# A change to a kernel

A Trainium2 kernel in raw Bass. Each change is traced through the code before it is run; then its result is given, and at the end why.

## The inputs

From the reference program:

~~~python
kernel_name = 'mk_decoder_preln_d1_seqx_r2_042e71'
~~~

The reference program's inputs, by name, type and shape:

~~~text
x: float32 [2, 2048, 512]
ctx_1024: float32 [2, 77, 512]
mask_BxS2_bk0: bool [2, 77]
L0_attn_Wq: float32 [512, 512]
L0_attn_bq: float32 [512]
L0_attn_Wk: float32 [512, 512]
L0_attn_bk: float32 [512]
L0_attn_Wv: float32 [512, 512]
L0_attn_bv: float32 [512]
L0_xattn_Wq: float32 [512, 32]
L0_xattn_bq: float32 [32]
L0_xattn_Wk: float32 [512, 32]
L0_xattn_bk: float32 [32]
L0_xattn_Wv: float32 [512, 32]
L0_xattn_bv: float32 [32]
L0_xattn_Wout: float32 [512, 512]
L0_xattn_bout: float32 [512]
L0_ffn_Wg: float32 [8, 512]
L0_ffn_W1: float32 [8, 512, 2048]
L0_ffn_W2: float32 [8, 1024, 512]
~~~

## The kernel

This version passes the check below. Parts that the changes do not touch are left out, as marked.

~~~python
from contextlib import ExitStack
import concourse.bass as bass
from concourse import mybir
F32 = mybir.dt.float32
F32R = mybir.dt.float32r
BF16 = mybir.dt.bfloat16
U32 = mybir.dt.uint32
I32 = mybir.dt.int32
U8 = mybir.dt.uint8
ALU = mybir.AluOpType
ACT = mybir.ActivationFunctionType
AX = mybir.AxisListType
P = 128
D = 512
KC = D // P
NB, S = 2, 2048
N = NB * S
GT = 512
NG = S // GT
TI = GT // P
H, HD = 8, 64
PAIRS = H // 2
HW = HD + 1
PW = 2 * HW
CK, XH = 77, 32
BR = 33
PADW = 96
EX, TOPK, INNER = 8, 2, 1024
CAP = int(N * TOPK * 1.25 / EX)
ET = CAP // P
FJ = INNER // P
W1P, W2P = FJ, FJ // 2
WP = W1P + W2P
STG = 4
CHUNKS = [4, 4, 2]
QA = NG - 2
JOBS = [2 * TI if g < QA else TI for g in range(NG)]
FIRST = [sum(JOBS[:g]) for g in range(NG)]
JA, JT = sum(JOBS), NG * 2 * TI
JB = JT - JA
POS = TI * PADW
SLOTS = EX * CAP
PHANTOM = CAP
TRASH = SLOTS + PHANTOM
TABLE = TRASH + N * TOPK
LN_EPS, Z_EPS, SIG_EPS = 1e-5, 1e-6, 1e-8
DVE_B, POOL_B = 123, 19
def decoder(nc, x, wq, wk, wv, bq, bk, bv, ctxT, xwqT, xbq, xwk, xbk, xwv4, xbv4, wout, bout,
            mask, wg, w1, w2, out):
    x3d = nc.dram_tensor("x3_rows", (N + P, D), F32, kind="Internal").ap()
    table = nc.dram_tensor("slot_table", (TABLE, 2), U32, kind="Internal").ap()
    base = 16512
    front_at, ffn_at, keep_at = [0], [0], [0]
    def place(name, shape, dt, cursor):
        size = 2 if dt == BF16 else 1 if dt == U8 else 4
        for n in shape[1:]:
            size *= n
        t = nc.alloc_sbuf_tensor_at(name, list(shape), dt, offset=base + cursor[0])
        cursor[0] += (size + 31) // 32 * 32
        return t
    def keep(name, shape, dt=F32):
        return place(name, shape, dt, keep_at)
    ident = keep("ident", [P, P])
    tri = keep("tri", [P, P], BF16)
    onesb = keep("onesb", [P, P], BF16)
    ones = keep("ones", [P, P])
    ones_r = keep("ones_r", [BR, P], F32R)
    bq_c = keep("bq_c", [P, KC])
    bq_neg = keep("bq_neg", [P, KC])
    bk_rows = keep("bk_rows", [BR, D])
    bk_parts = keep("bk_parts", [BR, D], F32R)
    bv_row = keep("bv_row", [1, D])
    ksum_row = keep("ksum_row", [1, D])
    wqk = keep("wqk", [P, KC, NB * PADW])
    wgp = keep("wgp", [P, KC, PADW])
    sbias = keep("sbias", [P, NB, CK])
    maskf = keep("maskf", [P, NB, CK])
    kv = keep("kv", [P, PAIRS, PW])
    half_neg = keep("half_neg", [P, TI])
    half_pos = keep("half_pos", [P, TI])
    iota8 = keep("iota8", [P, EX])
    iota8i = keep("iota8i", [P, EX], I32)
    tok = keep("tok", [P, TI, TOPK])
    toki = keep("toki", [P, TI, TOPK], I32)
    trash = keep("trash", [P, TI, TOPK])
    trashi = keep("trashi", [P, TI, TOPK], I32)
    carry = keep("carry", [P, EX])
    st, mv = ([keep(f"{n}{q}", [P, TI, w]) for q in range(2)] for n, w in (("st", 6), ("mv", 2)))
    var_e, rstd, neg_mean, shift = ([keep(f"{n}{q}", [P, TI]) for q in range(2)]
# ... lines 90 to 126 left out
    def fr(name, shape, dt=F32):
        return place(name, shape, dt, front_at)
    wq_hi, wq_lo, wk_hi, wk_lo = (fr(n, [P, KC, D], F32R) for n in ("wq_hi", "wq_lo", "wk_hi", "wk_lo"))
    x_in = fr("x_in", [P, TI, D])
    xn = fr("xn", [P, TI, D])
# ... lines 132 to 158 left out
    def alias(name, shape, dt, at):
        return place(name, shape, dt, [at])
# ... lines 161 to 170 left out
    wout_sb = place("wout_sb", [P, KC, D], F32, s_at)
# ... lines 172 to 179 left out
    bout_sb = place("bout_sb", [1, D], F32, s_at)
    mask_sb = place("mask_sb", [P, NB * CK], U8, s_at)
    wg_sb = place("wg_sb", [P, KC, EX], F32, s_at)
# ... lines 183 to 186 left out
    def ff(name, shape, dt=F32):
        return place(name, shape, dt, ffn_at)
# ... lines 189 to 202 left out
    with ExitStack() as ctx:
        pg = ctx.enter_context(nc.psum_tensor("pg", [P, 4, 512], F32))
        pt = [ctx.enter_context(nc.psum_tensor(f"pt{i}", [P, 512], F32)) for i in range(2)]
        pj = [ctx.enter_context(nc.psum_tensor(f"pj{i}", [P, 512], F32)) for i in range(2)]
        def sem(name):
            return ctx.enter_context(nc.semaphore(name))
        s_xattn_in = sem("xattn_weights_loaded")
        s_wout_in = sem("wout_mask_wg_loaded")
        s_wk_in = sem("wk_loaded")
        s_wq_in = sem("wq_loaded")
# ... lines 213 to 219 left out
        s_xset = sem("xattn_psum_ready")
        s_xev = sem("xattn_copied")
        s_vpev = sem("vp_copied")
        s_init = sem("dram_initialised")
# ... lines 224 to 258 left out
        s_s = sem("scores_psum_ready")
        s_sev = sem("scores_copied")
        s_s2 = sem("score_stats_ready")
        s_sig = sem("sigma_ready")
# ... lines 263 to 267 left out
        s_lgp = sem("logits_psum_ready")
        s_lgev = sem("logits_copied")
        s_gd = sem("gate_diff_ready")
        s_ge = sem("gate_exp_ready")
        s_hot = sem("onehot_ready")
        s_pos = sem("positions_psum_ready")
        s_posev = sem("positions_copied")
        s_dest = sem("slots_ready")
        s_scat = sem("slots_written")
        s_st = sem("x2_x3_stored")
        s_meta = sem("meta_ready")
        s_wst = [sem(f"w_piece_loaded{i}") for i in range(STG)]
        s_w_hi = sem("w_hi_ready")
        s_w_lo = sem("w_lo_ready")
        s_etab = sem("expert_table_loaded")
        s_etc = sem("expert_table_copied")
        s_xg = sem("rows_gathered")
        s_xet = sem("xe_psum_ready")
        s_xehi = sem("xe_hi_ready")
        s_xelo = sem("xe_lo_ready")
        s_h = sem("h_psum_ready")
        s_gl = sem("gelu_ready")
        s_hp = sem("gelu_gate_ready")
        s_hghi = sem("hg_hi_ready")
        s_hglo = sem("hg_lo_ready")
        s_y = sem("expert_out_psum_ready")
        s_yev = sem("expert_out_scaled")
        s_add = sem("rows_added")
        x_g = x.rearrange("(b g i p) d -> b g p i d", b=NB, g=NG, i=TI, p=P)
        out_g = out[0:N, :].rearrange("(b g i p) d -> b g p i d", b=NB, g=NG, i=TI, p=P)
        x3_g = x3d[0:N, :].rearrange("(b g i p) d -> b g p i d", b=NB, g=NG, i=TI, p=P)
        table_t = table[0:TRASH, :].rearrange("(t p) w -> p t w", p=P)
        XATTN_LOADS, WOUT_LOADS, WK_LOADS, WQ_LOADS, WV_LOADS = 7, 4, 3, 2, 2
        def batch_of(view, b):
            return view[bass.ds(b, 1)].rearrange("o g p i d -> (o g) p i d")
        block = ctx.enter_context(nc.Block())
        def wait(engine, semaphore, value):
            engine.wait_ge(semaphore, value)
        def wait_alone(engine, semaphore, value):
            if not isinstance(value, int):
                engine.to_reg(value)
            engine.wait_ge(s_const, 2)
            engine.wait_ge(semaphore, value)
        @block.sync
        def _(sp):
            xattn = ((ctx_sb[:], ctxT), (xwk_sb[:], xwk), (xwv_sb[:], xwv4), (xbk_sb[:], xbk),
                     (xbv_sb[:], xbv4), (xwqT_sb[:], xwqT), (xbq_sb[:], xbq))
            for dst, src in xattn:
                sp.dma_start(dst, src).then_inc(s_xattn_in, 16)
            sp.dma_start(x_in[:], x_g[0, 0]).then_inc(s_xin, 16)
            for dst, src in ((wk_raw[:], wk.rearrange("(k p) n -> p k n", p=P)),
                             (bk_rows[0:1, :], bk), (bk_rows[BR - 1:BR, :], bk)):
                sp.dma_start(dst, src).then_inc(s_wk_in, 16)
            for dst, src in ((wq_raw[:], wq.rearrange("(k p) n -> p k n", p=P)), (bq_c[:], bq)):
                sp.dma_start(dst, src).then_inc(s_wq_in, 16)
            for dst, src in ((wout_sb[:], wout.rearrange("(k p) n -> p k n", p=P)), (bout_sb[:], bout),
                             (wg_sb[:], wg), (mask_sb[:], mask.partition_broadcast(P))):
                sp.dma_start(dst, src).then_inc(s_wout_in, 16)
            for dst, src in ((wv_sb[:], wv.rearrange("(k p) n -> p k n", p=P)), (bv_row[:], bv)):
                sp.dma_start(dst, src).then_inc(s_wv_in, 16)
            sp.wait_ge(s_const, 1)
            sp.dma_start(table_t, tabinit[:].bitcast(U32)).then_inc(s_init, 16)
            sp.wait_ge(s_vpev, NB)
            sp.wait_ge(s_xev, 3)
            sp.wait_ge(s_init, 16)
            with sp.Fori(0, NB) as b:
                x_b = batch_of(x_g, b)
                out_b, x3_b = batch_of(out_g, b), batch_of(x3_g, b)
                for g in range(1, NG):
                    sp.wait_ge(s_xn, b * NG + g)
                    sp.dma_start(x_in[:], x_b[g]).then_inc(s_xin, 16)
                for g in range(2):
                    sp.dma_start(xr[g][:], x_b[g]).then_inc(s_xr, 16)
                    wait_alone(sp, s_xr, b * 16 * NG + 16 * (g + 1))
                wait_alone(sp, s_xn, b * NG + NG)
                with sp.If(b < NB - 1):
                    sp.dma_start(x_in[:], x_g[NB - 1, 0]).then_inc(s_xin, 16)
                sp.wait_ge(s_kv, b + 1)
                sp.dma_start(xr[2][:], x_b[2]).then_inc(s_xr, 16)
                wait_alone(sp, s_xr, b * 16 * NG + 48)
                for g in range(NG):
                    sp.wait_ge(s_x2t, (b * NG + g + 1) * TI)
                    sp.dma_start(out_b[g], xr[g % 3][:]).then_inc(s_st, 16)
                    sp.wait_ge(s_xn3, (b * NG + g + 1) * TI)
                    sp.dma_start(x3_b[g], xn3[:]).then_inc(s_st, 16)
                    wait_alone(sp, s_st, b * 32 * NG + 32 * (g + 1))
                    if g + 3 < NG:
                        sp.dma_start(xr[g % 3][:], x_b[g + 3]).then_inc(s_xr, 16)
            def piece(e, s):
                if s < W1P:
                    return w1[e, s]
                return w2[e].rearrange("(q f p) n -> q p f n", q=W2P, p=P)[s - W1P]
            def dst(s):
                t = stage[s % STG]
                return t[:] if s < W1P else t[:].rearrange("p (f n) -> p f n", f=2)
            sp.wait_ge(s_kv, NB)
            for s in range(WP):
                if s == W1P:
                    sp.wait_ge(s_scat, 16 + 16 * TI * TOPK * NB * NG)
                    sp.dma_start(etab_next[:], table_t[:, 0:ET]).then_inc(s_etab, 16)
                if s >= STG:
                    sp.wait_ge(s_w_lo, s - STG + 1)
                sp.dma_start(dst(s), piece(0, s)).then_inc(s_wst[s % STG], 16)
            with sp.Fori(1, EX) as e:
                sp.wait_ge(s_etc, e)
                sp.dma_start(etab_next[:], table_t[:, bass.ds(e * ET, ET)]).then_inc(s_etab, 16)
                for s in range(WP):
                    sp.wait_ge(s_w_lo, e * WP + s - STG + 1)
                    if s < W1P:
                        src = w1[bass.ds(e, 1), s].rearrange("o p n -> (o p) n")
                    else:
                        src = w2[bass.ds(e, 1)].rearrange("o (q f p) n -> (o q) p f n",
                                                          q=W2P, p=P)[s - W1P]
                    sp.dma_start(dst(s), src).then_inc(s_wst[s % STG], 16)
            sp.wait_ge(s_etc, EX)
            sp.dma_start(etab_next[:], table_t[:, EX * ET:(EX + 1) * ET]).then_inc(s_etab, 16)
# ... lines 384 to 386 left out
        def _(pool):
            p = nc.gpsimd
            n = [0]
            def step(ins):
                n[0] += 1
                ins.then_inc(s_pself, 1)
                pool.wait_ge(s_pself, n[0])
# ... lines 394 to 404 left out
            p.memset(wqk[:], 0.0)
            p.memset(wgp[:], 0.0)
            p.memset(half_neg[:], -0.5)
            p.memset(half_pos[:], 0.5)
            p.memset(carry[:], 0.0)
            p.memset(zero8[:], 0.0)
            p.memset(metaf[:], 0.0)
            p.iota(iota8i[:], pattern=[[1, EX]], base=0, channel_multiplier=0)
            p.iota(toki[:], pattern=[[P, TI], [0, TOPK]], base=0, channel_multiplier=1)
            p.iota(trashi[:], pattern=[[TOPK * P, TI], [P, TOPK]], base=TRASH,
                   channel_multiplier=1).then_inc(s_const, 1)
            pool.wait_ge(s_const, 1)
            p.dma_start(x3d[N:N + P, :], zrow[:]).then_inc(s_scat, 16)
            p.dma_start(out[N:N + P, :], zrow[:]).then_inc(s_add, 16)
            def first_rstd(b):
                wait_alone(pool, s_stat, b * 2 * NG + 1)
                p.tensor_scalar(var_e[0][:], mv[0][:, :, 1], LN_EPS, None, ALU.add).then_inc(s_pfirst, 1)
                wait_alone(pool, s_pfirst, b + 1)
                p.tensor_tensor(rstd[0][:], var_e[0][:], half_neg[:], ALU.pow).then_inc(s_rstd, 1)
# ... lines 424 to 427 left out
            with pool.Fori(0, NB) as b:
                n[0] = 0
                def link(ins):
                    n[0] += 1
                    ins.then_inc(s_pool, 1)
                    wait_alone(pool, s_pool, b * POOL_B + n[0])
                ns = [0]
                def inverse_std(q):
                    link(p.tensor_scalar(var_e[q][:], mv[q][:, :, 1], LN_EPS, None, ALU.add))
                    return p.tensor_tensor(rstd[q][:], var_e[q][:], half_neg[:], ALU.pow)
                def shift_of(q):
                    return p.tensor_tensor(shift[q][:], neg_mean[q][:], rstd[q][:], ALU.mult)
                def rsqrt_var():
                    ns[0] += 1
                    wait_alone(pool, s_stat, b * 2 * NG + ns[0])
                    inverse_std(0).then_inc(s_rstd, 1)
                def norm2():
                    ns[0] += 1
                    wait_alone(pool, s_stat, b * 2 * NG + ns[0])
                    p.tensor_scalar(neg_mean[0][:], mv[0][:, :, 0], -1.0, None, ALU.mult)
                    link(inverse_std(0))
                    shift_of(0).then_inc(s_rstd, 1)
                def norm3(g):
                    wait_alone(pool, s_stat2, b * NG + g + 1)
                    if g:
                        wait_alone(pool, s_xn3, (b * NG + g) * TI)
                    p.tensor_scalar(neg_mean[1][:], mv[1][:, :, 0], -1.0, None, ALU.mult)
                    link(inverse_std(1))
                    shift_of(1).then_inc(s_rstd2, 1)
                def k_sums(g, tiles):
                    for i in tiles:
                        wait_alone(pool, s_fm, b * JA + FIRST[g] + i + 1)
                        if g == 0 and i == 0:
                            ins = p.tensor_copy(k_sum[:], kf[i % 2][:])
                        else:
                            wait_alone(pool, s_ks, b * NG * TI + g * TI + i)
                            ins = p.tensor_tensor(k_sum[:], k_sum[:], kf[i % 2][:], ALU.add)
                        ins.then_inc(s_ks, 1)
                def late_q(jobs):
                    for s in jobs:
                        wait_alone(pool, s_feat, b * JT + JA + s + 1)
                        p.tensor_tensor(qT[QA + s // KC][:, s % KC, :], fe[s % 2][:], frl[s % 2][:],
                                        ALU.add).then_inc(s_fmq, 1)
                def sigma(g):
                    wait_alone(pool, s_s2, b * NG + g + 1)
                    p.tensor_tensor(sig[:, :, 1], sig[:, :, 0], half_pos[:], ALU.pow).then_inc(s_sig, 1)
                def scatter(g):
                    wait_alone(pool, s_dest, b * NG + g + 1)
                    for c in range(TI * TOPK):
                        p.indirect_dma_start(
                            out=table, out_offset=bass.IndirectOffsetOnAxis(ap=dest[:, c:c + 1], axis=0),
                            in_=pack[:, c, :], in_offset=None).then_inc(s_scat, 16)
                ns[0] = 1
                for g in range(NG):
# ... lines 482 to 505 left out
            def gather(src_tab, t0, tiles):
                for i in range(tiles):
                    p.indirect_dma_start(
                        out=xg[:, i, :], out_offset=None, in_=x3d,
                        in_offset=bass.IndirectOffsetOnAxis(ap=src_tab[:, t0 + i, 0:1], axis=0)
                    ).then_inc(s_xg, 16)
# ... lines 512 to 514 left out
            with pool.Fori(0, EX) as e:
# ... lines 516 to 521 left out
                def ahead(c, tiles, from_next):
                    wait_alone(pool, s_xet, tb + 4 * c + CHUNKS[c])
                    if from_next:
                        wait_alone(pool, s_etab, 16 * (e + 2))
                        gather(etab_next, 0, tiles)
                    else:
                        gather(etab, 4 * (c + 1), tiles)
                def add_rows(c):
                    for i in range(CHUNKS[c]):
                        t = 4 * c + i
                        wait_alone(pool, s_yev, tb + t + 2)
                        wait_alone(pool, s_add, 16 + 16 * (tb + t))
                        p.indirect_dma_start(
                            out=out, out_offset=bass.IndirectOffsetOnAxis(ap=etab[:, t, 0:1], axis=0),
                            in_=ost[i % 2][:], in_offset=None, compute_op=ALU.add).then_inc(s_add, 16)
                with pool.If(count > 4 * P):
                    ahead(0, CHUNKS[1], False)
# ... lines 539 to 551 left out
        def _(act):
# ... lines 553 to 556 left out
            act.wait_ge(s_wk_in, 16 * WK_LOADS)
            a.activation(wk_hi[:], wk_raw[:], ACT.Copy).then_inc(s_whi, 1)
            act.wait_ge(s_bk, 1)
            a.activation(bk_parts[0:1, :], bk_rows[0:1, :], ACT.Copy)
# ... lines 561 to 566 left out
            with act.Fori(0, NB) as b:
                def turned_hi(g):
                    for k in range(KC):
                        act.wait_ge(s_t, b * NG * KC + g * KC + k + 1)
                        a.activation(xT[g][0][:, k, :], pt[k % 2][:], ACT.Copy).then_inc(s_thi, 1)
                def exp_relu(i, bias):
                    a.activation(fe[i][:], pj[i][:], ACT.Exp, bias=bias)
                    a.activation(frl[i][:], pj[i][:], ACT.Relu, bias=bias).then_inc(s_feat, 1)
                def job(g, j):
                    act.wait_ge(s_proj, b * JT + FIRST[g] + j + 1)
                    if g or j >= 2:
                        act.wait_ge(s_fm, b * JA + FIRST[g] + j - 1)
                    exp_relu(j % 2, 0.0 if j < TI else bq_c[:, j - TI:j - TI + 1])
                def late_q(jobs):
                    for s in jobs:
                        act.wait_ge(s_proj, b * JT + JA + s + 1)
                        if s >= 2:
                            act.wait_ge(s_fmq, b * JB + s - 1)
                        i, c = s % 2, slice(s % KC, s % KC + 1)
                        a.activation(fe[i][:], pj[i][:], ACT.Relu, bias=bq_neg[:, c], scale=-1.0
                                     ).then_inc(s_relu, 1)
                        a.activation(frl[i][:], pj[i][:], ACT.Relu, bias=bq_c[:, c])
                        act.wait_ge(s_relu, b * JB + s + 1)
                        a.activation(fe[i][:], fe[i][:], ACT.Exp, scale=-1.0).then_inc(s_feat, 1)
                def khi(g, i):
                    act.wait_ge(s_fm, b * JA + FIRST[g] + i + 1)
                    a.activation(k_hi[:, i, :], kf[i % 2][:], ACT.Copy).then_inc(s_khi, 1)
# ... lines 594 to 607 left out
                act.wait_ge(s_krow, b + 1)
                a.activation(ksum_row[:], pj[0][0:1, :], ACT.Copy).then_inc(s_krev, 1)
                nt = [0]
                BT = (2 * TI + 1) * NG
                def turned(dst):
                    bank = pt[nt[0] % 2]
                    nt[0] += 1
                    act.wait_ge(s_bt, b * BT + nt[0])
                    a.activation(dst, bank[0:dst.shape[0]].rearrange("p (k t) -> p k t", t=P) if len(dst.shape) == 3
                                 else bank[0:dst.shape[0], :], ACT.Copy).then_inc(s_btev, 1)
                def normalise(dst, src, q, done, dstT):
                    for i in range(TI + 1):
                        if i < TI:
                            a.activation(dst[:, i, :], src[:, i, :], ACT.Identity, bias=shift[q][:, i:i + 1],
                                         scale=rstd[q][:, i:i + 1]).then_inc(done, 1)
                        if i >= 1:
                            turned(dstT[:, :, (i - 1) * P:i * P])
# ... lines 625 to 648 left out
            def w_dst(s):
                return (w1_hi[:, s].rearrange("p k n -> p (k n)") if s < W1P else
                        w2_hi[:, 2 * (s - W1P):2 * (s - W1P) + 2].rearrange("p f n -> p (f n)"))
            def split(e, s, final=None):
                act.wait_ge(s_wst[s % STG], e * (16 * WP // STG) + 16 * (s // STG + 1))
                if final is not None:
                    act.wait_ge(s_h, final * FJ + s + 1)
                a.activation(w_dst(s), stage[s % STG][:], ACT.Copy).then_inc(s_w_hi, 1)
            def evac_x(first, tiles):
                for i in tiles:
                    act.wait_ge(s_xet, first + i + 1)
                    a.activation(xe_hi[:, :, i * P:(i + 1) * P],
                                 pt[i % 2][:].rearrange("p (k t) -> p k t", k=KC), ACT.Copy).then_inc(s_xehi, 1)
# ... lines 662 to 716 left out
        def _(pe):
            def three(o, lh, ll, rh, rl, start, stop):
                nc.tensor.matmul(o, lh, rh, start=start, stop=False)
                nc.tensor.matmul(o, lh, rl, start=False, stop=False)
                return nc.tensor.matmul(o, ll, rh, start=False, stop=stop)
# ... lines 722 to 729 left out
            ins.then_inc(s_xset, 1)
            pe.wait_ge(s_xev, 1)
            for m in range(KC):
                mm(pt[m // 3][:, m % 3 * NB * CK:(m % 3 + 1) * NB * CK], xwqT_sb[:, m * P:(m + 1) * P], kT[:],
                   start=True, stop=True)
            mm(pt[1][:, NB * CK:2 * NB * CK], bq_b[:], kT[:], start=True, stop=True).then_inc(s_xset, 1)
            pe.wait_ge(s_wout_in, 16 * WOUT_LOADS)
            for b in range(NB):
                for r in range(KC):
                    mm(pg[0:CK, b, :], vT[:, b * CK:(b + 1) * CK], wout_sb[:, r, :], start=r == 0, stop=False)
                mm(pg[0:CK, b, :], ones[0:1, 0:CK], bout_sb[:], start=False, stop=True).then_inc(s_xset, 1)
            pe.wait_ge(s_xev, 3)
            pe.wait_ge(s_vpev, NB)
            pe.wait_ge(s_wlo, 3)
            pe.wait_ge(s_whi, 3)
            with pe.Fori(0, NB) as b:
                def turn(g, chunks):
                    pe.wait_ge(s_xn, b * NG + g + 1)
                    for k in chunks:
                        if g or k >= 2:
                            pe.wait_ge(s_tlo, b * NG * KC + g * KC + k - 1)
                        for i in range(TI):
                            ins = nc.tensor.transpose(pt[k % 2][:, i * P:(i + 1) * P],
                                                      xn[:, i, k * P:(k + 1) * P], ident[:])
                        ins.then_inc(s_t, 1)
                def q_job(o, m, x_hi, x_lo):
                    for k in range(KC):
                        ins = three(o, wq_hi[:, k, m], wq_lo[:, k, m], x_hi[:, k, :], x_lo[:, k, :],
                                    k == 0, k == KC - 1)
                    ins.then_inc(s_proj, 1)
                def project(g):
                    x_hi, x_lo = xT[g]
                    for j in range(JOBS[g]):
                        if j == 0:
                            pe.wait_ge(s_tlo, b * NG * KC + (g + 1) * KC)
                        if g or j >= 2:
                            pe.wait_ge(s_feat, b * JT + FIRST[g] + j - 1)
                        o = pj[j % 2][:]
                        if j < TI:
                            tk = slice(j * P, (j + 1) * P)
                            mm(o, ones_r[:], bk_parts[:], start=True, stop=False)
                            for k in range(KC):
                                ins = three(o, x_hi[:, k, tk], x_lo[:, k, tk], wk_hi[:, k, :], wk_lo[:, k, :],
                                            False, k == KC - 1)
                            ins.then_inc(s_proj, 1)
                        else:
                            q_job(o, slice((j - TI) * P, (j - TI + 1) * P), x_hi, x_lo)
                def late_q(jobs):
                    for s in jobs:
                        if s >= 2:
                            pe.wait_ge(s_feat, b * JT + JA + s - 1)
                        q_job(pj[s % 2][:], slice(s % KC * P, (s % KC + 1) * P), *xT[QA + s // KC])
                def gram(g, tiles):
                    pe.wait_ge(s_xnlo, b * NG + g + 1)
                    for i in tiles:
                        pe.wait_ge(s_klo, b * NG * TI + g * TI + i + 1)
                        for c in range(KC):
                            m = slice(c * P, (c + 1) * P)
                            ins = three(pg[:, c, :], xn_hi[:, i, m], xn_lo[:, i, m], k_hi[:, i, :], k_lo[:, i, :],
                                        g == 0 and i == 0, g == NG - 1 and i == TI - 1)
                    return ins
# ... lines 791 to 801 left out
                pe.wait_ge(s_feat, b * JT + JA)
                mm(pj[0][0:1, :], ones[:, 0:1], k_sum[:], start=True, stop=True).then_inc(s_krow, 1)
                pe.wait_ge(s_krev, b + 1)
                for m in range(KC):
                    mm(pj[1][:, m:m + 1], ksum_row[0:1, m * P:(m + 1) * P], ones[0:1, 0:1], start=True, stop=True)
                pe.wait_ge(s_gev, b + 1)
                pe.wait_ge(s_wv_in, 16 * WV_LOADS)
                for m in range(KC):
                    cols = slice(m * P, (m + 1) * P)
                    for c in range(KC):
                        mm(pt[0][:, cols], gT[:, c, cols], wv_sb[:, c, cols], start=c == 0, stop=False)
                    ins = mm(pt[0][:, cols], ksum_row[0:1, cols], bv_row[0:1, cols], start=False, stop=True)
                ins.then_inc(s_kv, 1)
                def attend(g, tiles):
                    if g >= QA:
                        pe.wait_ge(s_fmq, b * JB + (g - QA + 1) * KC)
                    if g >= 2 and tiles[0] == 0:
                        pe.wait_ge(s_x2t, (b * NG + g - 1) * TI)
                    for i in tiles:
                        n = b * NG * TI + g * TI + i
                        if g or i >= 2:
                            pe.wait_ge(s_oev, n - 1)
                        for q in range(PAIRS):
                            ins = mm(pg[:, 2 * (i % 2) + q // 2, (q % 2) * PW:(q % 2 + 1) * PW],
                                     qT[g][:, q, i * P:(i + 1) * P], kv[:, q, :], start=True, stop=True)
                        ins.then_inc(s_o, 1)
                nt = [0]
                BT = (2 * TI + 1) * NG
                def bank():
                    if nt[0] >= 2:
                        pe.wait_ge(s_btev, b * BT + nt[0] - 1)
                    nt[0] += 1
                    return pt[(nt[0] - 1) % 2]
                def turn_and_multiply(src, done, turned, g, out, w, ready):
                    for i in range(TI + 1):
                        if i < TI:
                            pe.wait_ge(done, (b * NG + g) * TI + i + 1)
                            to = bank()
                            for k in range(KC):
                                ins = nc.tensor.transpose(to[:, k * P:(k + 1) * P], src[:, i, k * P:(k + 1) * P],
                                                          ident[:])
                            ins.then_inc(s_bt, 1)
                        if i >= 1:
                            pe.wait_ge(s_btev, b * BT + nt[0] - (1 if i < TI else 0))
                            for k in range(KC):
                                ins = mm(out[:, (i - 1) * PADW:i * PADW], turned[:, k, (i - 1) * P:i * P], w(k),
                                         start=k == 0, stop=k == KC - 1)
                    ins.then_inc(ready, 1)
                def scores(g):
                    if g < 2:
                        pe.wait_ge(s_feat, b * JT + (JT if g else JA + 3))
                    if g:
                        pe.wait_ge(s_sev, b * NG + g)
                    if g >= 3:
                        pe.wait_ge(s_posev, b * NG + g - 2)
                    turn_and_multiply(xn2, s_xn2, xT2, g, pj[0],
                                      lambda k: wqk[:, k, bass.ds(b * PADW, PADW)], s_s)
                def logits(g):
                    if g:
                        pe.wait_ge(s_lgev, b * NG + g)
                    turn_and_multiply(xn3, s_xn3, xT3, g, pj[1], lambda k: wgp[:, k, :], s_lgp)
                def turn_exp(g):
                    pe.wait_ge(s_e, b * NG + g + 1)
                    to = bank()
                    for i in range(TI):
                        ins = nc.tensor.transpose(to[0:CK, i * P:(i + 1) * P], sc[:, i, :], ident[:])
                    ins.then_inc(s_bt, 1)
                def values(g):
                    pe.wait_ge(s_btev, b * BT + nt[0])
                    pe.wait_ge(s_oev, (b * NG + min(g + 2, NG)) * TI)
                    for i in range(TI):
                        mm(pg[:, i, :], sT[:, i * P:(i + 1) * P], vp[:, bass.ds(b * D, D)],
                           start=True, stop=True).then_inc(s_x2p, 1)
                def positions(g):
                    pe.wait_ge(s_hot, b * NG + g + 1)
                    if g:
                        pe.wait_ge(s_posev, b * NG + g)
                    pe.wait_ge(s_sev, b * NG + min(g + 3, NG))
                    for i in range(TI):
                        for q in range(i + 1):
                            mm(pj[0][:, POS + i * EX:POS + (i + 1) * EX], (tri if q == i else onesb)[:],
                               hot[:, q, :], start=q == 0, stop=q == i)
                    for q in range(TI):
                        ins = mm(pj[0][:, POS + TI * EX:POS + (TI + 1) * EX], onesb[:], hot[:, q, :],
                                 start=q == 0, stop=q == TI - 1)
                    ins.then_inc(s_pos, 1)
                pe.wait_ge(s_kvev, b + 1)
                attend(0, range(2))
                late_q(range(1))
                attend(0, range(2, TI))
                late_q(range(1, 3))
                for g in range(NG + 2):
                    if g == NG:
                        positions(g - 2)
                    if 1 <= g <= NG:
                        values(g - 1)
                    if g < NG:
                        scores(g)
                    if g >= 2 and g != NG:
                        positions(g - 2)
                    if 1 <= g <= NG:
                        logits(g - 1)
                    if g + 1 < NG:
                        attend(g + 1, range(2))
                    if g == 0:
                        pe.wait_ge(s_sev, b * NG + 1)
                        late_q(range(3, JB - 2))
                    if g < NG:
                        turn_exp(g)
                    if g == 0:
                        late_q(range(JB - 2, JB - 1))
                    if g + 1 < NG:
                        attend(g + 1, range(2, TI))
                    if g == 0:
                        late_q(range(JB - 1, JB))
                assert nt[0] == BT
            pe.wait_ge(s_meta, 1)
            def turn_rows(first, tiles, total):
                pe.wait_ge(s_xg, 16 * (first + total))
                for i in tiles:
                    if i >= 2:
                        pe.wait_ge(s_xelo, first + i - 1)
                    for k in range(KC):
                        ins = nc.tensor.transpose(pt[i % 2][:, k * P:(k + 1) * P], xg[:, i, k * P:(k + 1) * P],
                                                  ident[:])
                    ins.then_inc(s_xet, 1)
            turn_rows(0, range(CHUNKS[0]), CHUNKS[0])
            with pe.Fori(0, EX) as e:
                count = pe.value_load(meta[0:1, 0, bass.ds(e, 1)], min_val=0, max_val=CAP)
                tb = pe.value_load(meta[0:1, 1, bass.ds(e, 1)], min_val=0, max_val=EX * ET)
                ib = pe.value_load(meta[0:1, 2, bass.ds(e, 1)], min_val=0, max_val=EX * 3)
                def up(c, tiles):
                    w = tiles * P
                    pe.wait_ge(s_xelo, tb + 4 * c + CHUNKS[c])
                    for j in range(FJ):
                        if c == 0:
                            pe.wait_ge(s_w_lo, e * WP + j + 1)
                        if j >= 2:
                            pe.wait_ge(s_hp, (ib + c) * FJ + j - 1)
                        for half in range(2):
                            m = slice(half * P, (half + 1) * P)
                            for k in range(KC):
                                ins = three(pg[:, 2 * half + j % 2, 0:w], w1_hi[:, j, k, m], w1_lo[:, j, k, m],
                                            xe_hi[:, k, 0:w], xe_lo[:, k, 0:w], k == 0, k == KC - 1)
                        ins.then_inc(s_h, 1)
                def down(c, tiles, ahead):
# ... lines 948 to 951 left out
                    for i in range(CHUNKS[c]):
                        m = slice(i * P, (i + 1) * P)
                        pe.wait_ge(s_yev, tb + 4 * c + max(i, 1))
                        if i < tiles:
                            for j in range(FJ):
                                if i == 0:
                                    pe.wait_ge(s_hglo, (ib + c) * FJ + j + 2)
                                ins = three(pj[i % 2][:], hg_hi[:, j, m], hg_lo[:, j, m], w2_hi[:, j, :],
                                            w2_lo[:, j, :], j == 0, j == FJ - 1)
                        else:
                            ins = mm(pj[i % 2][:], w1_hi[:, 0, 0, 0:P], w2_hi[:, 0, :], start=True, stop=True)
                        ins.then_inc(s_y, 1)
                        if i == 0 and ahead > 2:
                            turn_rows(following, range(2, ahead), ahead)
                def chunk(c, tiles, ahead):
                    up(c, tiles)
                    down(c, tiles, ahead)
                def last_chunk(c):
                    with pe.If(count > (4 * c + 3) * P):
                        chunk(c, 4, CHUNKS[0])
                    with pe.Else():
                        with pe.If(count > (4 * c + 2) * P):
                            chunk(c, 3, CHUNKS[0])
                        with pe.Else():
                            chunk(c, 2, CHUNKS[0])
# ... lines 977 to 983 left out
                with pe.Else():
                    last_chunk(0)
        @block.vector
        def _(dve):
            v = nc.vector
            n = [0]
            def step(ins):
                n[0] += 1
                ins.then_inc(s_dself, 1)
                dve.wait_ge(s_dself, n[0])
            def low(dst, src, hi):
                return v.tensor_tensor(dst, src, hi.bitcast(F32), ALU.subtract)
            def first_stats(b):
                dve.wait_ge(s_xin, 16 * (b * NG + 1))
                for i in range(TI):
                    ins = v.bn_stats(st[0][:, i, :], x_in[:, i, :])
                ins.then_inc(s_first, 1)
                wait_alone(dve, s_first, b + 1)
                for i in range(TI):
                    ins = v.bn_aggr(mv[0][:, i, :], st[0][:, i, :])
                ins.then_inc(s_stat, 1)
            def normalise(b, g):
                dve.wait_ge(s_rstd, b * 2 * NG + g + 1)
                for i in range(TI):
                    ins = v.tensor_scalar(xn[:, i, :], x_in[:, i, :], mv[0][:, i, 0:1], rstd[0][:, i:i + 1],
                                          ALU.subtract, ALU.mult)
                ins.then_inc(s_xn, 1)
            dve.wait_ge(s_xattn_in, 16 * XATTN_LOADS)
            v.tensor_copy(bq_b[:], xbq_sb[:].broadcast_to([XH, P]))
            dve.wait_ge(s_xset, 1)
            v.tensor_scalar(kT[:], pj[0][0:XH, 0:NB * CK], xbk_sb[:], float(D) ** -0.5, ALU.add, ALU.mult)
            v.tensor_scalar(vT[:], pj[1][:, 0:NB * CK], xbv_sb[:], None, ALU.add).then_inc(s_xev, 1)
            first_stats(0)
            dve.wait_ge(s_const, 2)
            dve.wait_ge(s_xset, 2)
            for m in range(KC):
                v.tensor_copy(wqk[:, m, :].rearrange("p (b c) -> p b c", b=NB)[:, :, 0:CK],
                              pt[m // 3][:, m % 3 * NB * CK:(m % 3 + 1) * NB * CK]
                              .rearrange("p (b c) -> p b c", b=NB))
            v.tensor_copy(sbias[:], pt[1][:, NB * CK:2 * NB * CK].rearrange("p (b c) -> p b c", b=NB)
                          ).then_inc(s_xev, 1)
            normalise(0, 0)
            dve.wait_ge(s_whi, 1)
            low(wk_lo[:], wk_raw[:], wk_hi[:]).then_inc(s_wlo, 1)
            dve.wait_ge(s_whi, 2)
            low(bk_parts[BR - 1:BR, :], bk_rows[BR - 1:BR, :], bk_parts[BR - 1:BR, :]).then_inc(s_wlo, 1)
            dve.wait_ge(s_wq_in, 16 * WQ_LOADS)
            v.tensor_scalar(bq_neg[:], bq_c[:], -1.0, None, ALU.mult)
            dve.wait_ge(s_whi, 3)
            low(wq_lo[:], wq_raw[:], wq_hi[:]).then_inc(s_wlo, 1)
            dve.wait_ge(s_wout_in, 16 * WOUT_LOADS)
            v.tensor_scalar(maskf[:].rearrange("p b c -> p (b c)"), mask_sb[:], -1e-32, None, ALU.mult)
            v.tensor_copy(iota8[:], iota8i[:]).then_inc(s_hglo, 1)
            v.tensor_copy(tok[:], toki[:])
            v.tensor_copy(trash[:], trashi[:])
            v.tensor_copy(wgp[:, :, 0:EX], wg_sb[:]).then_inc(s_xev, 1)
            dve.wait_ge(s_xev, 3)
            with dve.Fori(0, NB) as b:
                n[0] = 0
                def link(ins, alone=False):
                    n[0] += 1
                    ins.then_inc(s_dve, 1)
                    (wait_alone if alone else wait)(dve, s_dve, b * DVE_B + n[0])
                def aggregate(q=0):
                    for i in range(TI):
                        ins = v.bn_aggr(mv[q][:, i, :], st[q][:, i, :])
                    ins.then_inc(s_stat2 if q else s_stat, 1)
                def stats_in(g, tiles):
                    if tiles[0] == 0:
                        dve.wait_ge(s_xin, 16 * (b * NG + g + 1))
                    for i in tiles:
                        ins = v.bn_stats(st[0][:, i, :], x_in[:, i, :])
                    return ins
                def turned_lo(g):
                    for k in range(KC):
                        dve.wait_ge(s_thi, b * NG * KC + g * KC + k + 1)
                        low(xT[g][1][:, k, :], pt[k % 2][:], xT[g][0][:, k, :]).then_inc(s_tlo, 1)
                def job(g, j):
                    dve.wait_ge(s_feat, b * JT + FIRST[g] + j + 1)
                    if j < TI:
                        if g or j >= 2:
                            dve.wait_ge(s_ks, b * NG * TI + g * TI + j - 1)
                            dve.wait_ge(s_klo, b * NG * TI + g * TI + j - 1)
                        dst = kf[j % 2][:]
                    else:
                        dst = qT[g][:, j - TI, :]
                    v.scalar_tensor_tensor(dst, fe[j % 2][:], 1.0, frl[j % 2][:], ALU.min, ALU.add
                                           ).then_inc(s_fm, 1)
                for g in range(NG):
                    turned_lo(g)
                    dve.wait_ge(s_xnhi, b * NG + g + 1)
                    low(xn_lo[:], xn[:], xn_hi[:]).then_inc(s_xnlo, 1)
                    for j in range(max(JOBS[g], TI + 1)):
                        if j < JOBS[g]:
                            job(g, j)
                        if 1 <= j <= TI:
                            dve.wait_ge(s_khi, b * NG * TI + g * TI + j)
                            dve.wait_ge(s_fm, b * JA + FIRST[g] + j)
                            low(k_lo[:, j - 1, :], kf[(j - 1) % 2][:], k_hi[:, j - 1, :]).then_inc(s_klo, 1)
                        if g + 1 < NG:
                            if j == 0:
                                stats_in(g + 1, range(2))
                            if j == 1:
                                link(stats_in(g + 1, range(2, TI)), True)
                                aggregate()
                            if j == 3:
# ... lines 1090 to 1097 left out
                v.tensor_copy(kv[HD:P, :, HW:HW + HD], kvp[HD:P, :, HD:P])
                v.tensor_copy(kv[0:HD, :, HD], pj[1][0:HD, 0:PAIRS])
                v.tensor_copy(kv[HD:P, :, HW + HD], pj[1][HD:P, 0:PAIRS]).then_inc(s_kvev, 1)
                def attention_out(g):
                    x1 = xr[g % 3]
                    dve.wait_ge(s_xr, 16 * (b * NG + g + 1))
                    for pair in range(TI // 2):
                        for q in range(2):
                            dve.wait_ge(s_o, b * NG * TI + g * TI + 2 * pair + q + 1)
                            ins = v.tensor_scalar(den[:, q], pg[:, 2 * q:2 * q + 2, HD:HD + 3 * HW + 1:HW],
                                                  Z_EPS, None, ALU.add)
                        link(ins)
                        for q in range(2):
                            ins = v.reciprocal(zz[:, q], den[:, q])
                        link(ins)
                        for q in range(2):
                            v.tensor_tensor(
                                kf[q][:].rearrange("p (a h c) -> p a h c", a=2, h=4),
                                pg[:, 2 * q:2 * q + 2, 0:4 * HW].rearrange("p a (h w) -> p a h w", w=HW)[:, :, :, 0:HD],
                                zz[:, q].unsqueeze(3).broadcast_to([P, 2, 4, HD]), ALU.mult).then_inc(s_oev, 1)
                        dve.wait_ge(s_oev, b * NG * TI + g * TI + 2 * pair + 2)
                        for q in range(2):
# ... lines 1120 to 1122 left out
                        for q in range(2):
                            ins = v.bn_stats(st[0][:, 2 * pair + q, :], x1[:, 2 * pair + q, :])
                    link(ins, True)
                    aggregate()
                def score_stats(g):
                    dve.wait_ge(s_s, b * NG + g + 1)
                    v.tensor_tensor(sc[:], pj[0][:, 0:POS].rearrange("p (i c) -> p i c", c=PADW)[:, :, 0:CK],
                                    sbias[:, bass.ds(b, 1), :].broadcast_to([P, TI, CK]), ALU.add).then_inc(s_sev, 1)
                    dve.wait_ge(s_sev, b * NG + g + 1)
                    for i in range(TI):
                        ins = v.bn_stats(st2[:, i, :], sc[:, i, :])
                    link(ins, True)
                    for i in range(TI):
                        ins = v.bn_aggr(mv2[:, i, :], st2[:, i, :])
                    link(ins)
                    v.tensor_scalar(sig[:, :, 0], mv2[:, :, 1], CK / (CK - 1.0), None, ALU.mult).then_inc(s_s2, 1)
                def softmax(g):
                    dve.wait_ge(s_sig, b * NG + g + 1)
                    link(v.tensor_scalar(sig[:, :, 2], sig[:, :, 1], SIG_EPS, None, ALU.add))
                    link(v.reciprocal(sig[:, :, 3], sig[:, :, 2]))
                    for i in range(TI):
                        ins = v.tensor_scalar(sc[:, i, :], sc[:, i, :], mv2[:, i, 0:1], sig[:, i, 3:4],
                                              ALU.subtract, ALU.mult)
                    link(ins)
                    link(v.tensor_tensor(sc[:], sc[:], maskf[:, bass.ds(b, 1), :].broadcast_to([P, TI, CK]), ALU.add))
                    link(v.tensor_reduce(smax[:], sc[:], AX.X, ALU.max))
                    v.tensor_tensor(sc[:], sc[:], smax[:].unsqueeze(2).broadcast_to([P, TI, CK]),
                                    ALU.subtract).then_inc(s_ex, 1)
                def cross_out(g):
                    x2 = xr[g % 3]
                    for i in range(TI + 1):
                        m = b * NG * TI + g * TI + i
                        if i < TI:
                            dve.wait_ge(s_x2p, m + 1)
                            v.scalar_tensor_tensor(x2[:, i, :], pg[:, i, :], sinv[:, i:i + 1], x2[:, i, :],
                                                   ALU.mult, ALU.add).then_inc(s_x2t, 1)
                        if i >= 1:
                            dve.wait_ge(s_x2t, m)
# ... lines 1161 to 1163 left out
                def sums(g):
                    dve.wait_ge(s_e, b * NG + g + 1)
                    link(v.tensor_reduce(ssum[:], sc[:], AX.X, ALU.add))
                    link(v.reciprocal(sinv[:], ssum[:]))
                def route(g):
                    dve.wait_ge(s_lgp, b * NG + g + 1)
                    v.tensor_copy(lg[:], pj[1][:, 0:TI * PADW].rearrange("p (i c) -> p i c", c=PADW)[:, :, 0:EX]
                                  ).then_inc(s_lgev, 1)
                    wait_alone(dve, s_lgev, b * NG + g + 1)
                    for i in range(TI):
                        ins = v.max(top[:, i, :], lg[:, i, :])
# ... lines 1175 to 1184 left out
                def gates(g):
                    dve.wait_ge(s_ge, b * NG + g + 1)
                    link(v.tensor_scalar(gs[:], ge[:], 1.0, None, ALU.add))
                    link(v.reciprocal(gate[:, :, 0], gs[:]))
                    link(v.tensor_tensor(gate[:, :, 1], ge[:], gate[:, :, 0], ALU.mult))
                def place_tokens(g):
# ... lines 1191 to 1193 left out
                    v.tensor_tensor(carry[:], pj[0][:, POS + TI * EX:POS + (TI + 1) * EX], carry[:],
                                    ALU.add).then_inc(s_posev, 1)
                    link(v.tensor_tensor(ohp[:], oh[:], pos[:].unsqueeze(2).broadcast_to([P, TI, TOPK, EX]), ALU.mult))
                    link(v.tensor_reduce(pe_[:], ohp[:], AX.X, ALU.add))
# ... lines 1198 to 1246 left out
            def w_parts(s):
                if s < W1P:
                    return [t[:, s].rearrange("p k n -> p (k n)") for t in (w1_lo, w1_hi)]
                return [t[:, 2 * (s - W1P):2 * (s - W1P) + 2].rearrange("p f n -> p (f n)") for t in (w2_lo, w2_hi)]
            def split(e, s):
                dve.wait_ge(s_w_hi, e * WP + s + 1)
                lo, hi = w_parts(s)
                low(lo, stage[s % STG][:], hi).then_inc(s_w_lo, 1)
            def evac_x(first, tiles):
                for i in range(tiles):
                    dve.wait_ge(s_xehi, first + i + 1)
                    low(xe_lo[:, :, i * P:(i + 1) * P], pt[i % 2][:].rearrange("p (k t) -> p k t", k=KC),
                        xe_hi[:, :, i * P:(i + 1) * P]).then_inc(s_xelo, 1)
# ... lines 1260 to 1262 left out
            with dve.Fori(0, EX) as e:
# ... lines 1264 to 1266 left out
                def jobs(c):
                    w = CHUNKS[c] * P
                    for j in range(FJ + 1):
                        if j < FJ:
                            dve.wait_ge(s_gl, (ib + c) * FJ + j + 1)
                            dve.wait_ge(s_hglo, (ib + c) * FJ + max(j, 1))
                            v.tensor_tensor(hp[j % 2][:, 0:w], gl[j % 2][:, 0:w], pg[:, 2 + j % 2, 0:w],
                                            ALU.mult).then_inc(s_hp, 1)
                        if j >= 1:
                            dve.wait_ge(s_hghi, (ib + c) * FJ + j)
                            dve.wait_ge(s_hp, (ib + c) * FJ + j)
                            low(hg_lo[:, j - 1, 0:w], hp[(j - 1) % 2][:, 0:w],
                                hg_hi[:, j - 1, 0:w]).then_inc(s_hglo, 1)
                        if c == 0 and 2 <= j < 2 + W2P:
                            split(e, W1P + j - 2)
# ... lines 1282 to 1296 left out
def kernel(x, ctx_1024, mask_BxS2_bk0, L0_attn_Wq, L0_attn_bq, L0_attn_Wk, L0_attn_bk, L0_attn_Wv,
# ... lines 1298 to 1302 left out
    def a(t):
        return np.asarray(t)
    arrays = {
# ... lines 1306 to 1311 left out
        "xwv4": np.tile(a(L0_xattn_Wv), (1, P // XH)).reshape(KC, P, P).transpose(1, 0, 2),
        "xbv4": np.tile(a(L0_xattn_bv), P // XH).reshape(P, 1),
# ... lines 1314 to 1321 left out
    for name, value in arrays.items():
        arrays[name] = value = np.ascontiguousarray(value)
        args[name] = nc.dram_tensor(name, value.shape, mybir.dt.from_np(value.dtype), kind="ExternalInput").ap()
    args["out"] = nc.dram_tensor("out_rows", (N + P, D), F32, kind="ExternalOutput").ap()
# ... lines 1326 to 1329 left out
~~~

## The check

Each version is built for the chip and then run in the instruction-level simulator with its race detector on. The run must end, and the outputs must be finite and agree with the reference within bounds. A version can fail by a data race, a semaphore race, a deadlock, NaN or inf, wrong values, a read of memory that it has not written, or a refusal by the build. The simulator fills memory that was never written with NaN and refuses most reads of bytes that still belong to an earlier tile. The race detector takes semaphore waits and drains, with what follows from them, as order. Queue order serves between TensorE's matmuls and transposes, except in the row-tile case below; on another engine it does not order a compute instruction's write after an earlier compute instruction's read, whatever the distance. It also counts as data races, when nothing orders them, two engines on one PSUM bank and 32-partition quadrant, reads included; two matmuls from different row tiles of one tiling mode into one bank and quadrant; and two Pool instructions in which different Q7 cores both read or both write the same 16 partitions, the cores being counted from each operand's start partition. A wait on an engine's compute instruction covers its earlier compute instructions. Most reads of SBUF or PSUM bytes last written under another tensor's name are refused, padding included.

## Change 1, to the kernel above

~~~diff
--- before.py
+++ after.py
@@ -44,6 +44,7 @@
 TRASH = SLOTS + PHANTOM
 TABLE = TRASH + N * TOPK
 LN_EPS, Z_EPS, SIG_EPS = 1e-5, 1e-6, 1e-8
+WARM_VALUES, WARM_LAST = 14, 36
 DVE_B, POOL_B = 123, 19
 def decoder(nc, x, wq, wk, wv, bq, bk, bv, ctxT, xwqT, xbq, xwk, xbk, xwv4, xbv4, wout, bout,
             mask, wg, w1, w2, out):
@@ -315,14 +316,14 @@
             for dst, src in xattn:
                 sp.dma_start(dst, src).then_inc(s_xattn_in, 16)
             sp.dma_start(x_in[:], x_g[0, 0]).then_inc(s_xin, 16)
+            for dst, src in ((wout_sb[:], wout.rearrange("(k p) n -> p k n", p=P)), (bout_sb[:], bout),
+                             (wg_sb[:], wg), (mask_sb[:], mask.partition_broadcast(P))):
+                sp.dma_start(dst, src).then_inc(s_wout_in, 16)
             for dst, src in ((wk_raw[:], wk.rearrange("(k p) n -> p k n", p=P)),
                              (bk_rows[0:1, :], bk), (bk_rows[BR - 1:BR, :], bk)):
                 sp.dma_start(dst, src).then_inc(s_wk_in, 16)
             for dst, src in ((wq_raw[:], wq.rearrange("(k p) n -> p k n", p=P)), (bq_c[:], bq)):
                 sp.dma_start(dst, src).then_inc(s_wq_in, 16)
-            for dst, src in ((wout_sb[:], wout.rearrange("(k p) n -> p k n", p=P)), (bout_sb[:], bout),
-                             (wg_sb[:], wg), (mask_sb[:], mask.partition_broadcast(P))):
-                sp.dma_start(dst, src).then_inc(s_wout_in, 16)
             for dst, src in ((wv_sb[:], wv.rearrange("(k p) n -> p k n", p=P)), (bv_row[:], bv)):
                 sp.dma_start(dst, src).then_inc(s_wv_in, 16)
             sp.wait_ge(s_const, 1)
@@ -885,12 +886,20 @@
                         ins = mm(pj[0][:, POS + TI * EX:POS + (TI + 1) * EX], onesb[:], hot[:, q, :],
                                  start=q == 0, stop=q == TI - 1)
                     ins.then_inc(s_pos, 1)
+                def keep_warm(to, products):
+                    for _ in range(products):
+                        mm(to[:, 0:POS], wk_hi[:, 0, 0:P], wk_hi[:, 0, 0:POS], start=True, stop=True)
                 pe.wait_ge(s_kvev, b + 1)
                 attend(0, range(2))
                 late_q(range(1))
                 attend(0, range(2, TI))
                 late_q(range(1, 3))
                 for g in range(NG + 2):
+                    if 1 <= g <= NG:
+                        pe.wait_ge(s_sev, b * NG + g)
+                        if g >= 3:
+                            pe.wait_ge(s_posev, b * NG + g - 2)
+                        keep_warm(pj[0], WARM_VALUES)
                     if g == NG:
                         positions(g - 2)
                     if 1 <= g <= NG:
@@ -899,6 +908,9 @@
                         scores(g)
                     if g >= 2 and g != NG:
                         positions(g - 2)
+                    if g == NG:
+                        pe.wait_ge(s_lgev, b * NG + g - 1)
+                        keep_warm(pj[1], WARM_LAST)
                     if 1 <= g <= NG:
                         logits(g - 1)
                     if g + 1 < NG:
@@ -1023,6 +1035,12 @@
             v.tensor_copy(sbias[:], pt[1][:, NB * CK:2 * NB * CK].rearrange("p (b c) -> p b c", b=NB)
                           ).then_inc(s_xev, 1)
             normalise(0, 0)
+            dve.wait_ge(s_wout_in, 16 * WOUT_LOADS)
+            v.tensor_scalar(maskf[:].rearrange("p b c -> p (b c)"), mask_sb[:], -1e-32, None, ALU.mult)
+            v.tensor_copy(iota8[:], iota8i[:]).then_inc(s_hglo, 1)
+            v.tensor_copy(tok[:], toki[:])
+            v.tensor_copy(trash[:], trashi[:])
+            v.tensor_copy(wgp[:, :, 0:EX], wg_sb[:]).then_inc(s_xev, 1)
             dve.wait_ge(s_whi, 1)
             low(wk_lo[:], wk_raw[:], wk_hi[:]).then_inc(s_wlo, 1)
             dve.wait_ge(s_whi, 2)
@@ -1031,12 +1049,6 @@
             v.tensor_scalar(bq_neg[:], bq_c[:], -1.0, None, ALU.mult)
             dve.wait_ge(s_whi, 3)
             low(wq_lo[:], wq_raw[:], wq_hi[:]).then_inc(s_wlo, 1)
-            dve.wait_ge(s_wout_in, 16 * WOUT_LOADS)
-            v.tensor_scalar(maskf[:].rearrange("p b c -> p (b c)"), mask_sb[:], -1e-32, None, ALU.mult)
-            v.tensor_copy(iota8[:], iota8i[:]).then_inc(s_hglo, 1)
-            v.tensor_copy(tok[:], toki[:])
-            v.tensor_copy(trash[:], trashi[:])
-            v.tensor_copy(wgp[:, :, 0:EX], wg_sb[:]).then_inc(s_xev, 1)
             dve.wait_ge(s_xev, 3)
             with dve.Fori(0, NB) as b:
                 n[0] = 0
~~~

### Trace

1. The diff, hunk by hunk.
   - Constants: `WARM_VALUES, WARM_LAST = 14, 36`.
   - SP: the four `s_wout_in` loads (wout_sb, bout_sb, wg_sb, mask_sb) move ahead of the wk and wq loads.
   - PE: `keep_warm` is defined; it writes `to[:, 0:POS]` from `wk_hi`.
   - PE loop, g=1..4: a wait on `s_sev`, from g=3 also on `s_posev`, then 14 products into pj[0].
   - PE loop, g=4: a wait on `s_lgev`, then 36 products into pj[1].
   - DVE: the maskf, iota8, tok, trash, wgp block, with its `s_hglo` and `s_xev` increments, moves ahead of the three `low` calls.

2. SP loads. None of them waits for anything and each group keeps its own semaphore: 4 loads give 64 = `16 * WOUT_LOADS`. The destinations were already written without mutual order, so swapping them adds no hazard. Closed.

3. DVE block. mask_sb and wg_sb are covered by the moved `dve.wait_ge(s_wout_in, 16 * WOUT_LOADS)`. iota8i, toki, trashi and the wgp memset are covered by `dve.wait_ge(s_const, 2)`, which stands earlier. `s_hglo` still starts at 1.

4. Does `s_xev >= 3` now come too early? It no longer implies that wk_raw and wq_raw have been read. PE also waits `pe.wait_ge(s_wlo, 3)`, so PE is covered. SP enters its loop on `s_xev` 3, and its first load writes x_in after `s_xn >= 1`, from `normalise(0, 0)`. Its xr loads come after the g=3 trip, `s_xn >= 3`, which DVE posts in its loop after all three `low` calls. DVE's own loop starts with `turned_lo(0)`, which waits on `s_thi`, fed by `s_t` from PE after `s_wlo` 3. Closed. No cycle arises either: the wout loads now come first and depend on nothing.

5. Legality of `keep_warm`. lhsT is `wk_hi[:, 0, 0:P]`, 128 by 128; rhs is 128 by 384; POS = 4*96 = 384 fp32 = 1536 bytes, inside one bank. Both are F32R, written by ACT, and PE waited `s_whi` 3. In b=1, SP loads `stage` after `s_kv` NB; whether stage overlaps wk_hi is in lines left out, so nothing is concluded there.

6. Numbers for pj[0]: JOBS = [8, 8, 4, 4], JA = 24, JT = 32, JB = 8, QA = 2. The bank has three kinds of user: scores, positions, and the even `late_q` jobs s = 0, 2, 4, 6, which ACT reads.

7. Scores and positions against the warm products. At g=1 the wait is `s_sev` b*4+1, so scores(0) has been copied. At g=3, `s_posev` b*4+1 covers positions(0), issued at g=2. At g=4, `s_sev` b*4+4 and `s_posev` b*4+2 cover scores(3) and positions(1); positions(2) is issued after the products. Those users are ordered.

8. Is `late_q` job 6 ordered before the g=1 products? The PE sequence at g=0 is: scores(0), attend(1, 0..1), wait `s_sev` b*4+1, jobs 3 to 5, turn_exp(0), job 6 into pj[0], attend(1, 2..3), job 7 into pj[1]. Job 7 waits `s_feat, b * JT + JA + s - 1`, with s=7: b*32+30. Job 6 posts its `s_feat` as b*32+31 (`JA + s + 1`). So job 7's wait proves only job 5 was read.

9. Other waits between job 6 and the products: attend(1) with i=2, 3 waits `s_oev` n-1, where n = b*16+6 and b*16+7. DVE posts these from attention_out(1), whose printed lines wait on `s_xr`, `s_o` and its own chains, not on ACT's reading of job 6; three of its lines are left out. At g=1 the new wait is `s_sev` b*4+1, already passed before jobs 3 to 5. It adds nothing.

10. ACT's side: job 6 runs `a.activation(fe[i][:], pj[i][:], ACT.Relu, ...)` and `a.activation(frl[i][:], pj[i][:], ACT.Relu, ...)` with i=0, after `s_proj` b*32+31. These read pj[0] over all partitions. The product `mm(to[:, 0:POS], ...)` writes columns 0 to 383 of the same bank with `start=True`. What ordered the next pj[0] write was `pe.wait_ge(s_feat, b * JT + (JT if g else JA + 3))` in scores(1), asking for b*32+32. That line stands after `keep_warm` and values(0), too late for the new writes. The suspicion is followed to a failure: ACT reads and PE writes share bank and quadrants with no order. The values of the late query projection can be overwritten too.

11. pj[1] at g=4: `s_lgev` b*4+3 means logits(2) was copied, and job 7 was consumed long before through scores(1)'s `s_feat` b*32+32. Ordered.

12. Weighing. The start-up reordering holds. The unordered pair in step 10 appears in the first batch at g=1, whatever the timing. Wrong values could follow from it, but the unordered access is met first. The expected result is a data race on pj[0] between ACT's reads of job 6 and the first warm products.

Verdict before the run: it fails with a data race (chance of passing: 4 in 100).

### Result

The version failed with a data race.

~~~text
PsumBankConflict: PSUM bank conflict (core 0): PE WRITE(pj0) and the earlier Activation READ(pj0) both use PSUM bank 6, partitions 0-31, and nothing orders them: the earlier instruction is Activation instruction #125 and engine PE is only synchronized with Activation instructions through #122.
Prior Instruction I-1862 : ACT Activation out=[dt.float32@frl0_141_set:[[512, 128], [1, 512]]] in=[dt.float32@pj0_set:[[512, 128], [1, 512]], dt.float32@bq_c_54_set+2:[[4, 128], [1, 1]], 1, 0] func=ActivationFunctionType.Relu 
Current Instruction I-3716 :  PE Matmult wait:S[scores_copied]>=R[PE_tmp_2717] out=[dt.float32@pj0_set:[[512, 128], [1, 384]]] in=[dt.float32r@wk_hi_123_set:[[2048, 128], [1, 384]], dt.float32r@wk_hi_123_set:[[2048, 128], [1, 128]]] start_tensor_calc=True stop_tensor_calc=True tile_size=(128, 128) tile_position=(0, 0) 
~~~

## Trying a fix

Steps 8 to 10 found it: Activation #125, the `frl0` Relu, is job 6's read of pj0, and PE, synchronised through #122, lacks its `s_feat`. The g=1 products need `s_feat` b*32+31, that is `b * JT + JT - 1`, waited for just before them.

~~~diff
--- before.py
+++ after.py
@@ -900,4 +900,6 @@
                         if g >= 3:
                             pe.wait_ge(s_posev, b * NG + g - 2)
+                        if g == 1:
+                            pe.wait_ge(s_feat, b * JT + JT - 1)
                         keep_warm(pj[0], WARM_VALUES)
                     if g == NG:
~~~

Job 6 posts b*32+31 with its Exp, after both Relu reads of pj[0], so both reads come before the products. The wait adds no increment. Its risk is a deadlock if Activation's left-out order put job 6 behind `values(0)`, which is unlikely. The `s_posev` wait now stands before `values(2)`; `positions(2)` already waited so before `values(3)`. Left-out aliases of `wk_hi` remain a smaller risk. Chance of passing: 86 in 100.

The patched version passed the check.

The run confirms the added wait for `s_feat` b*32+31 and ends without the feared deadlock; the forecast had tied that risk to Activation's left-out order. The patch cures the race and keeps all the products. In each batch the g=1 products and `values(0)` now stand behind the wait for ACT's job 6. The patched version was not run on a chip, and no run tested the start-up hunks alone.

## Why change 1 failed

The rule that decides the case is the check's: two engines on one PSUM bank and quadrant need an order, reads included. Before the change, `scores(1)`'s wait for `s_feat` b*32+32 stood ahead of the next pj[0] write. The Trainium skill's PSUM page says that on a chip overlapping accesses raise `PSUM_COLLISION` and colliding reads return wrong data. A chip run can be harmed (not run).

The trace in hindsight. The forecast was right. Steps 8 and 10 decided it; recounted, their numbers and JA 24, JT 32, JB 8 hold.

Step 6 is false in "three kinds of user: scores, positions, and the even `late_q` jobs": pj[0] also takes the even jobs of `project` and `mm(pj[0][0:1, :], ones[:, 0:1], k_sum[:]`. Both come earlier in the trip and do not change the finding. Step 5 is false in placing the `stage` loads in b=1: they stand after SP's `Fori` over the batches has ended, so behind its last waits on `s_xn3` and `s_st` as well.

Step 9 leaned partly on left-out lines of attention_out; the message settles that they give no order. The patched version's pass settles that steps 4, 5, 7 and 11 hid no fault that the check sees.

To carry over. When filler matmuls are put into a PSUM bank that several stages share, list every earlier access to that bank and quadrant by another engine, and check that a wait of PE before the filler covers it, directly or through another engine. A wait that stands after the filler does not order the filler itself.
